# A change to a kernel

A Trainium2 kernel in raw Bass. Each change is traced through the code before it is run; then its result is given, and at the end why.

## The inputs

From the reference program:

~~~python
kernel_name = 'mk_cond_resid_d2_seqx_r2_80887e'
_drawn_inputs = setup_inputs
def setup_inputs(seed: int=0):
    np.random.seed(seed)
    _w = jnp.asarray
    def _rec_inputs():
        import jax
        import jax.numpy as jnp
        _rk = jax.random.key(seed)
        x = 0.5 + 0.2887 * jax.random.normal(jax.random.fold_in(_rk, 1), (2, 2048, 512), jnp.float32)
        _lenS = 2048 - jax.random.randint(jax.random.fold_in(_rk, 7), (2,), 0, max(1, 2048 // 4) + 1, jnp.int32)
        _lenS2 = 2048 - jax.random.randint(jax.random.fold_in(_rk, 8), (2,), 0, max(1, 2048 // 4) + 1, jnp.int32)
        condB_zX = jax.random.uniform(jax.random.fold_in(_rk, 11), (2,), jnp.float32, 0.0, 0.983423)
        condB_zY = jax.random.uniform(jax.random.fold_in(_rk, 12), (2,), jnp.float32, 0.0, 0.979075)
        condB_zR = jax.random.uniform(jax.random.fold_in(_rk, 13), (2,), jnp.float32, 0.0, 0.9968)
        itok_B_0_2 = jax.random.randint(jax.random.fold_in(_rk, 14), (2,), 0, 3, jnp.int32)
        return (x, condB_zX, condB_zY, condB_zR, itok_B_0_2)
    x, condB_zX, condB_zY, condB_zR, itok_B_0_2 = _rec_inputs()
    def _L0_cond_setup():
        import jax, jax.numpy as jnp
        import numpy as np
        key = jax.random.key(seed)
        k1, k2, k3, k4 = jax.random.split(key, 4)
        B, H, W = (64, 512, 512)
        return {'y': jax.random.uniform(k1, (B, H, W), dtype=jnp.float32), 'zX': jax.random.uniform(k2, (B, 1), dtype=jnp.float32), 'zY': jax.random.uniform(k3, (B, 1), dtype=jnp.float32), 'zR': jax.random.uniform(k4, (B, 1), dtype=jnp.float32), 'dx': 1, 'dy': 1}
    _L0_cond_all = _L0_cond_setup()
    _L0_cond_in = {k: v for k, v in _L0_cond_all.items() if k in ()}
    del _L0_cond_all
    def _L1_cond_setup():
        import jax, jax.numpy as jnp
        import numpy as np
        NEG_INF = -1e+30
        key = jax.random.key(seed)
        k1, k2, k3, k4, k5 = jax.random.split(key, 5)
        B, S, D, A = (16, 512, 512, 128)
        hidden = jax.random.normal(k1, (B, S, D), dtype=jnp.float32)
        W1 = jax.random.normal(k2, (D, A), dtype=jnp.float32) / np.sqrt(D)
        b1 = jax.random.normal(k3, (A,), dtype=jnp.float32) * 0.01
        v = jax.random.normal(k4, (A,), dtype=jnp.float32) / np.sqrt(A)
        prompt_type_ids = jax.random.randint(k5, (B,), 0, 3, dtype=jnp.int32)
        return {'hidden': hidden, 'W1': W1, 'b1': b1, 'v': v, 'prompt_type_ids': prompt_type_ids}
    _L1_cond_all = _L1_cond_setup()
    _L1_cond_in = {k: v for k, v in _L1_cond_all.items() if k in ('W1', 'b1', 'v')}
    del _L1_cond_all
    return {'x': x, 'condB_zX': condB_zX, 'condB_zY': condB_zY, 'condB_zR': condB_zR, 'itok_B_0_2': itok_B_0_2, 'L1_cond_W1': _L1_cond_in['W1'], 'L1_cond_b1': _L1_cond_in['b1'], 'L1_cond_v': _L1_cond_in['v']}
def setup_inputs(seed=0):
    import zlib
    import numpy as np
    out = dict(_drawn_inputs(seed))
    spreads = {}
    factors = {}
    for name, (base, spread) in spreads.items():
        noise = np.random.default_rng([zlib.crc32(name.encode()), seed]).standard_normal(out[name].shape)
        drawn = base * np.exp(spread * noise) if base else spread * noise
        out[name] = jnp.asarray(drawn.astype(out[name].dtype))
    for name, factor in factors.items():
        out[name] = (out[name] * factor).astype(out[name].dtype)
    return out
~~~

## The kernel

This version passes the check below. Parts that the changes do not touch are left out, as marked.

~~~python
from contextlib import ExitStack
import concourse.bass as bass
from concourse import mybir
NB = 2
S = 2048
D = 512
A = 128
P = 128
DC = D // P
R = P - 2
KG = 8
GB = 4
FULL = 2 * KG
REST = S - FULL * R
HALF = P // 2
PAIRS = NB * KG + 1
LAST = NB * FULL
TILES = LAST + 1
BIG = 1.0e30
V_MAX = 20.0
CLAMP = 80.0
XS = 4
OS = 7
WARM = 17
ORDER = (0, 2, 1, 3)
def build(nc, x, zX, zY, zR, itok, W1, b1, v, out):
    f32, i32 = mybir.dt.float32, mybir.dt.int32
    ALU, ACT = mybir.AluOpType, mybir.ActivationFunctionType
    ctx = ExitStack()
    with ctx:
        def sb(name, shape, dt=f32):
            return ctx.enter_context(nc.sbuf_tensor(name, shape, dt))
        def pb(name, shape):
            return ctx.enter_context(nc.psum_tensor(name, shape, f32))
        def sem(name):
            return ctx.enter_context(nc.semaphore(name))
        X1 = sb("X1", [P, TILES, D])
# ... lines 38 to 41 left out
        x1T = sb("x1T", [P, 2, DC, GB * P])
        outs = sb("outs", [P, OS, D])
        hT = sb("hT", [A, GB * P])
        M4 = sb("M4", [P, 2, GB, P])
        ident = sb("ident", [P, P])
        offd = sb("offd", [P, P])
        tri = sb("tri", [P, 3, P])
        maskT = sb("maskT", [P, 2, P])
        triC = sb("triC", [P, 2, P])
        onesC = sb("onesC", [P, 3, P])
        scl = sb("scl", [P, 2])
        bia = sb("bia", [P, 2])
        W1s = sb("W1s", [P, DC, A])
        b1s = sb("b1s", [A, 1])
        vs = sb("vs", [A, 1])
        vabs = sb("vabs", [A, 1])
# ... lines 58 to 60 left out
        one = sb("one", [P, 1])
        spare = sb("spare", [P, 1])
        cnti = sb("cnti", [P, FULL + 2], i32)
        cnt = sb("cnt", [P, FULL + 2])
        e = sb("e", [P, TILES])
        cs = sb("cs", [P, NB, FULL + 1])
        lc = sb("lc", [P, TILES])
        fac = sb("fac", [P, TILES])
# ... lines 69 to 75 left out
        fast = sb("fast", [P, NB])
# ... lines 77 to 79 left out
        XT = xs[:, :, :, :].rearrange("p a b d -> p (a b d)")
# ... lines 81 to 91 left out
        xps = pb("xps", [P, 2, D])
        tps = [pb(f"tps{k}", [P, D]) for k in range(2)]
        U = [pb(f"U{k}", [P, D]) for k in range(2)]
        hps = pb("hps", [P, D])
        sps = pb("sps", [P, D])
        LC = 64
# ... lines 98 to 103 left out
        s_msk = sem("s_msk")
# ... lines 105 to 107 left out
        s_v1 = sem("s_v1")
        s_bia = sem("s_bia")
# ... lines 110 to 114 left out
        s_ev = sem("s_ev")
        s_x1 = sem("s_x1")
        s_T = sem("s_T")
        s_xT = sem("s_xT")
        s_h = sem("s_h")
        s_hT = sem("s_hT")
        s_s = sem("s_s")
        s_e = sem("s_e")
        s_M = sem("s_M")
        s_cs = sem("s_cs")
        s_L = sem("s_L")
        s_lc = sem("s_lc")
        s_f = sem("s_f")
        s_c = sem("s_c")
        s_U = sem("s_U")
        s_o = sem("s_o")
# ... lines 131 to 142 left out
        def group(k):
            return (LAST,) if k == KG else tuple(range(GB * k, GB * k + GB))
        def in_order(j):
            return LAST if j == LAST else GB * (j // GB) + ORDER[j % GB]
        def place(i):
            k, b = divmod(i, GB)
            return b // 2, R * (2 * k + b % 2)
# ... lines 150 to 160 left out
        def _(sp):
            def load(p):
                to = xin[:, p % XS, :, :]
                if p >= XS:
                    sp.wait_ge(s_sq, p - XS + 1)
                    sp.wait_ge(s_xs, p - XS + 1)
                    sp.wait_ge(s_A, p - XS + 1)
                if p == PAIRS - 1:
                    for n in range(NB):
                        at = HALF * n
                        sp.dma_start(to[at:at + REST + 1, 0, :], x[n, S - REST - 1:S, :]).then_inc(s_x[p % XS][0], 16)
                        sp.dma_start(to[at + REST + 1:at + REST + 2, 0, :], x[n, S - 2:S - 1, :]).then_inc(s_x[p % XS][0], 16)
                    return
                for h, i in enumerate(tiles_of(p)):
                    n, r = place(i)
                    if r == 0:
                        sp.dma_start(to[2:P, h, :], x[n, 1:P - 1, :]).then_inc(s_x[p % XS][h], 16)
                        sp.dma_start(to[0:1, h, :], x[n, 1:2, :]).then_inc(s_x[p % XS][h], 16)
                        sp.dma_start(to[1:2, h, :], x[n, 0:1, :]).then_inc(s_x[p % XS][h], 16)
                    else:
                        sp.dma_start(to[:, h, :], x[n, r - 1:r - 1 + P, :]).then_inc(s_x[p % XS][h], 16)
            def store(j):
                i = in_order(j)
                src = outs[:, j % OS, :]
                sp.wait_ge(s_o, j + 1)
                if i == LAST:
                    for n in range(NB):
                        at = HALF * n + 1
                        sp.dma_start(out[n, S - REST:S, :], src[at:at + REST, :]).then_inc(s_store[j % OS], 16)
                else:
                    n, r = place(i)
                    sp.dma_start(out[n, r:r + R, :], src[1:R + 1, :]).then_inc(s_store[j % OS], 16)
            for p in range(XS):
                load(p)
            for k in range(KG + 1):
                for p in (2 * k + XS, 2 * k + XS + 1):
                    if p < PAIRS:
                        load(p)
                if k >= 1:
                    for m in range(GB):
                        store(GB * (k - 1) + m)
# ... lines 202 to 207 left out
        def _(act):
# ... lines 209 to 234 left out
            def keep_x1T(i):
                k = i // GB
                b = i - GB * k
                act.wait_ge(s_T, i + 1)
                if k >= 2:
                    act.wait_ge(s_h, k - 1)
                nc.scalar.activation(x1T[:, k % 2, :, b * P:(b + 1) * P],
                                     tps[i % 2][:, :].rearrange("p (c t) -> p c t", c=DC), ACT.Copy).then_inc(s_xT, 1)
            def tanh(k):
                w = P * len(group(k))
                act.wait_ge(s_h, k + 1)
                if k >= 1:
                    act.wait_ge(s_s, k)
                if k == 0:
                    act.wait_ge(s_w, 48)
                nc.scalar.activation(hT[:, 0:w], hps[:, 0:w], ACT.Tanh, bias=b1s[:, 0:1]).then_inc(s_hT, 1)
            def exp(k):
                i, w = GB * k, len(group(k))
                q = 1 if k == KG else 0
                act.wait_ge(s_s, k + 1)
                if k == 0:
                    act.wait_ge(s_bia, 2)
                nc.scalar.activation(e[:, i:i + w], sps[:, i:i + w], ACT.Exp,
                                     bias=bia[:, q:q + 1], scale=scl[:, q:q + 1]).then_inc(s_e, 1)
            def pair(p):
                if p < PAIRS:
                    x_scaled(p)
                    x_squared(p)
            pair(0)
            pair(1)
            pair(2)
            for k in range(KG + 1):
                for i in group(k):
                    keep_x1T(i)
                pair(2 * k + 3)
                tanh(k)
                pair(2 * k + 4)
                exp(k)
            act.wait_ge(s_fast, 1)
# ... lines 274 to 295 left out
        def _(pool):
            seq = [0]
            def link(ins):
                seq[0] += 1
                ins.then_inc(s_pool, 1)
                pool.wait_ge(s_pool, seq[0])
            def left_right(p):
                w = len(tiles_of(p))
                src, to = xs[:, p % 2, 0:w, :], lr[:, p % 3, 0:w, :]
                pool.wait_ge(s_xs, p + 1)
                if p >= 3:
                    pool.wait_ge(s_x1, p - 2)
                pool.tensor_tensor(to[:, :, 0:D:D - 1], src[:, :, 1:D - 1:D - 3], src[:, :, 1:D - 1:D - 3], ALU.add)
                pool.tensor_tensor(to[:, :, 1:D - 1], src[:, :, 0:D - 2], src[:, :, 2:D], ALU.add).then_inc(s_lr, 1)
            def add_lr(p):
                w = len(tiles_of(p))
                to = X1[:, 2 * p:2 * p + w, :]
                pool.wait_ge(s_ev, p + 1)
                pool.wait_ge(s_lr, p + 1)
                pool.tensor_tensor(to, to, lr[:, p % 3, 0:w, :], ALU.add).then_inc(s_x1, 1)
# ... lines 316 to 320 left out
            for side in (1, -1):
                link(pool.affine_select(out=offd[:, :], in_=offd[:, :], compare_op=ALU.not_equal, fill=1.0, base=side,
                                        pattern=[[-1, P]], channel_multiplier=1))
            pool.nop().then_inc(s_con, 1)
            def masks():
                link(pool.memset(scl[:, 0:1], 1.0))
                link(pool.affine_select(out=scl[:, 0:1], in_=scl[:, 0:1], compare_op=ALU.is_ge, fill=0.0, base=R,
                                        pattern=[[0, 1]], channel_multiplier=-1))
                link(pool.memset(scl[0:1, 0:1], 0.0))
                link(pool.memset(scl[:, 1:2], 0.0))
                for n in range(NB):
                    link(pool.memset(scl[HALF * n:HALF * n + REST, 1:2], 1.0))
                    link(pool.memset(scl[HALF * n:HALF * n + 1, 1:2], 0.0))
                    link(pool.memset(scl[HALF * n + REST:HALF * n + REST + 1, 1:2], 1.0))
                link(pool.memset(maskT[:, :, :], 1.0))
                link(pool.affine_select(out=maskT[:, 0, :], in_=maskT[:, 0, :], compare_op=ALU.is_ge, fill=0.0, base=0,
                                        pattern=[[1, P]], channel_multiplier=-1))
                link(pool.tensor_copy(maskT[:, 1, :], maskT[:, 0, :]))
                link(pool.memset(maskT[0:HALF, 1, HALF:P], 0.0))
                link(pool.tensor_copy(triC[:, :, :], maskT[:, :, :]))
                link(pool.memset(triC[0:1, :, 1:P], 0.0))
                link(pool.memset(triC[HALF:HALF + 1, 1, HALF + 1:P], 0.0))
                link(pool.tensor_copy(maskT[:, 0, 0:1], scl[:, 0:1]))
                link(pool.memset(onesC[:, :, :], 0.0))
                for q, (a, b) in enumerate(((1, P), (1, HALF), (HALF + 1, P))):
                    link(pool.tensor_copy(onesC[:, q, a:b], scl[:, 0:1].to_broadcast([P, b - a])))
                link(pool.iota(cnti[:, 0:FULL], pattern=[[R, FULL]], base=0, channel_multiplier=1))
                link(pool.iota(cnti[:, FULL:FULL + 2], pattern=[[-HALF, 2]], base=FULL * R, channel_multiplier=1))
                link(pool.tensor_copy(cnt[:, :], cnti[:, :]))
                link(pool.tensor_copy(cnt[HALF:P, FULL:FULL + 1], cnt[HALF:P, FULL + 1:FULL + 2]))
                link(pool.memset(cnt[0:1, :], 1.0))
                link(pool.memset(cs[:, :, 0:1], 0.0))
                pool.nop().then_inc(s_msk, 1)
# ... lines 354 to 356 left out
            left_right(2)
            masks()
            add_lr(1)
            for k in range(KG):
                if 2 * k + 3 < PAIRS:
                    left_right(2 * k + 3)
                add_lr(2 * k + 2)
                if 2 * k + 4 < PAIRS:
                    left_right(2 * k + 4)
                if 2 * k + 3 < PAIRS:
                    add_lr(2 * k + 3)
        @block.vector
        def _(dve):
            vec = nc.vector
            def chain(s):
                seq = [0]
                def link(ins):
                    seq[0] += 1
                    ins.then_inc(s, 1)
                    dve.wait_ge(s, seq[0])
                return link
            link = chain(s_dve)
            glink = [chain(s) for s in s_dg]
            def constants():
                dve.wait_ge(s_small, 48)
                for n in range(NB):
                    half = slice(HALF * n, HALF * (n + 1))
                    link(vec.tensor_copy(z[half, :, 2:3], z[half, :, n:n + 1]))
                link(vec.tensor_tensor(cdia[:, :], z[:, 0, :], z[:, 1, :], ALU.add))
                link(vec.scalar_tensor_tensor(out=cdia[:, :], in0=cdia[:, :], scalar=-2.0, in1=z[:, 2, :], op0=ALU.mult, op1=ALU.add))
                link(vec.tensor_scalar(cdia[:, :], cdia[:, :], 1.0, None, ALU.add))
                link(vec.tensor_scalar(nzR[:, :], z[:, 2, :], -1.0, None, ALU.mult))
                dve.wait_ge(s_con, 1)
            def tridiagonal(n):
                link(vec.tensor_scalar(tri[:, n, :], ident[:, :], cdia[:, n:n + 1], None, ALU.mult))
                vec.scalar_tensor_tensor(out=tri[:, n, :], in0=offd[:, :], scalar=z[:, 1, n:n + 1], in1=tri[:, n, :],
                                         op0=ALU.mult, op1=ALU.add).then_inc(s_tri, 1)
            def evict(p):
                w, n = len(tiles_of(p)), kind(p)
                dve.wait_ge(s_A, p + 1)
                dve.wait_ge(s_sq, p + 1)
                vec.scalar_tensor_tensor(out=X1[:, 2 * p:2 * p + w, :], in0=sq[:, p % 3, 0:w, :], scalar=nzR[:, n:n + 1],
                                         in1=xps[:, 0:w, :], op0=ALU.mult, op1=ALU.add).then_inc(s_ev, 1)
# ... lines 400 to 402 left out
            def biases():
                dve.wait_ge(s_v1, 1)
                dve.wait_ge(s_msk, 1)
                for q in range(2):
                    vec.tensor_scalar(bia[:, q:q + 1], scl[:, q:q + 1], sps[:, 511:512], -1.0, ALU.mult, ALU.mult).then_inc(s_bia, 1)
            def flags():
                dve.wait_ge(s_ti, 16)
                link(vec.tensor_copy(tf[:, :], ti[:, :]))
                link(vec.tensor_scalar(t[:, 0, :], tf[:, :], 0.0, None, ALU.is_equal))
                link(vec.tensor_scalar(t[:, 1, :], tf[:, :], 1.0, None, ALU.is_equal))
                link(vec.tensor_tensor(t[:, 2, :], t[:, 0, :], t[:, 1, :], ALU.add))
                link(vec.tensor_scalar(t[:, 2, :], t[:, 2, :], -1.0, 1.0, ALU.mult, ALU.add))
                for k, flag in enumerate((1, 0, 2)):
                    link(vec.tensor_scalar(allow[:, k, :], t[:, flag, :], -1.0, 1.0, ALU.mult, ALU.add))
                link(vec.tensor_scalar(pen[:, :, :], allow[:, :, :], BIG, -BIG, ALU.mult, ALU.add))
                link(vec.tensor_tensor(cslope[:, :], t[:, 0, :], t[:, 1, :], ALU.subtract))
                link(vec.tensor_scalar(cbase[:, :], t[:, 1, :], float(S + 1), None, ALU.mult))
                link(vec.scalar_tensor_tensor(out=cbase[:, :], in0=t[:, 2, :], scalar=float(S - 1), in1=cbase[:, :],
                                              op0=ALU.mult, op1=ALU.add))
                link(vec.tensor_scalar(fast[:, :], t[:, 0, :], 0.0, None, ALU.mult))
                link(vec.tensor_scalar(fast[:, :], fast[:, :], sps[:, 511:512], V_MAX, ALU.add, ALU.is_le))
                link(vec.tensor_tensor(fast[:, :], fast[:, :], t[:, 0, :], ALU.mult))
                vec.tensor_copy(fasti[:, :], fast[:, :]).then_inc(s_fast, 1)
            def first_carries():
                for n in range(NB):
                    i = 2 * n
                    dve.wait_ge(s_T, i + 1)
                    vec.memset(X1[0:1, i, :], 0.0).then_inc(s_c, 1)
            def carry(j):
                i = in_order(j)
                n, r = place(i)
                at, to = 0, i + 1 if i % 2 == 0 else i + GB - 1
                if r == R * (FULL - 1):
                    at, to = HALF * n, LAST
                dve.wait_ge(s_T, to + 1)
                dve.wait_ge(s_o, j + 1)
                vec.tensor_copy(X1[at:at + 1, to, :], outs[0:1, j % OS, :]).then_inc(s_c, 1)
            def weights(k):
                i, w = GB * k, len(group(k))
                dve.wait_ge(s_e, k + 1)
                if k >= 2:
                    dve.wait_ge(s_U, GB * (k - 1))
                if k == 0:
                    dve.wait_ge(s_msk, 1)
                mask = maskT[:, 1 if k == KG else 0, :].rearrange("p (o j) -> p o j", o=1).to_broadcast([P, w, P])
                each = e[:, i:i + w].rearrange("p (b o) -> p b o", o=1).to_broadcast([P, w, P])
                vec.tensor_tensor(M4[:, k % 2, 0:w, :], mask, each, ALU.mult).then_inc(s_M, 1)
                if k < KG:
                    for n in range(NB):
                        if k >= 1:
                            dve.wait_ge(s_cs, 2 * k)
                        vec.tensor_tensor_scan(cs[:, n, 2 * k + 1:2 * k + 3], one[:, 0:1].to_broadcast([P, 2]),
                                               e[:, i + 2 * n:i + 2 * n + 2], cs[:, n, 2 * k:2 * k + 1],
                                               ALU.mult, ALU.add).then_inc(s_cs, 1)
            def factors(k):
                i, w = GB * k, len(group(k))
                dve.wait_ge(s_L, k + 1)
                if k == KG:
                    vec.tensor_tensor(lc[:, i:i + 1], sps[:, LC + i:LC + i + 1], cnt[:, FULL:FULL + 1], ALU.mult).then_inc(s_lc, 1)
                else:
                    count = cnt[:, 2 * k:2 * k + 2].rearrange("p (o h) -> p o h", o=1).to_broadcast([P, NB, 2])
                    vec.tensor_tensor(lc[:, i:i + w].rearrange("p (n h) -> p n h", n=NB),
                                      sps[:, LC + i:LC + i + w].rearrange("p (n h) -> p n h", n=NB), count, ALU.mult).then_inc(s_lc, 1)
                dve.wait_ge(s_lc, k + 1)
                vec.reciprocal(fac[:, i:i + w], lc[:, i:i + w]).then_inc(s_f, 1)
            def output(j):
                i = in_order(j)
                dve.wait_ge(s_U, j + 1)
                dve.wait_ge(s_f, j // GB + 1)
                if j >= OS:
                    dve.wait_ge(s_store[j % OS], 16 * (j // OS))
                vec.scalar_tensor_tensor(out=outs[:, j % OS, :], in0=U[j % 2][:, :], scalar=fac[:, i:i + 1], in1=X1[:, i, :],
                                         op0=ALU.mult, op1=ALU.add).then_inc(s_o, 1)
                if j < LAST:
                    carry(j)
# ... lines 478 to 481 left out
            tridiagonal(2)
# ... lines 483 to 485 left out
            for k in range(KG + 1):
                j = GB * (k - 1)
                if 2 * k + 2 < PAIRS:
                    evict(2 * k + 2)
                if k == 0:
                    flags()
                    first_carries()
                else:
                    output(j)
                    output(j + 1)
                if 2 * k + 3 < PAIRS:
                    evict(2 * k + 3)
                weights(k)
                if k >= 1:
                    output(j + 2)
                    output(j + 3)
                factors(k)
            output(LAST)
# ... lines 504 to 608 left out
        def _(pe):
            mm = nc.tensor.matmul
            def stencil(p):
                n = kind(p)
                if p >= 1:
                    pe.wait_ge(s_ev, p)
                pe.wait_ge(s_tri, n + 1)
                for h, i in enumerate(tiles_of(p)):
                    x_there(pe, p, h)
                    last = mm(xps[:, h, :], tri[:, n, :], xin[:, p % XS, h, :], start=True, stop=True)
                last.then_inc(s_A, 1)
            def turn(i):
                pe.wait_ge(s_x1, i // 2 + 1)
                if i >= 2:
                    pe.wait_ge(s_xT, i - 1)
                for c in range(DC):
                    last = nc.tensor.transpose(tps[i % 2][:, c * P:(c + 1) * P], X1[:, i, c * P:(c + 1) * P], ident[:, :])
                last.then_inc(s_T, 1)
            def w1_product(k):
                w = P * len(group(k))
                pe.wait_ge(s_xT, group(k)[-1] + 1)
                if k >= 1:
                    pe.wait_ge(s_hT, k)
                else:
                    pe.wait_ge(s_w, 48)
                for c in range(DC):
                    last = mm(hps[:, 0:w], W1s[:, c, :], x1T[:, k % 2, c, 0:w], start=(c == 0), stop=(c == DC - 1))
                last.then_inc(s_h, 1)
            def scores(k):
                pe.wait_ge(s_hT, k + 1)
                if k >= 1:
                    pe.wait_ge(s_f, k)
                else:
                    pe.wait_ge(s_bia, 2)
                    pe.wait_ge(s_fast, 1)
                for b, i in enumerate(group(k)):
                    last = mm(sps[:, i:i + 1], hT[:, b * P:(b + 1) * P], vs[:, 0:1], start=True, stop=True)
                last.then_inc(s_s, 1)
            def lengths(k):
                i, w = GB * k, len(group(k))
                to = sps[:, LC + i:LC + i + w]
                pe.wait_ge(s_e, k + 1)
                pe.wait_ge(s_msk, 1)
                if k == KG:
                    pe.wait_ge(s_cs, 2 * KG)
                    mm(to, triC[:, 1, :], e[:, i:i + 1], start=True, stop=False)
                    mm(to, onesC[:, 1, :], cs[:, 0, FULL:FULL + 1], start=False, stop=False)
                    mm(to, onesC[:, 2, :], cs[:, 1, FULL:FULL + 1], start=False, stop=True).then_inc(s_L, 1)
                else:
                    pe.wait_ge(s_cs, 2 * (k + 1))
                    mm(to, triC[:, 0, :], e[:, i:i + w], start=True, stop=False)
                    mm(to, onesC[:, 0, :], cs[:, :, 2 * k:2 * k + 2], start=False, stop=True).then_inc(s_L, 1)
            def pooled(j):
                i, k = in_order(j), j // GB
                pe.wait_ge(s_M, k + 1)
                pe.wait_ge(s_c, j + 2 if j == LAST else j + 1)
                if j >= 2:
                    pe.wait_ge(s_o, j - 1)
                mm(U[j % 2][:, :], M4[:, k % 2, i - GB * k, :], X1[:, i, :], start=True, stop=True).then_inc(s_U, 1)
            pe.wait_ge(s_con, 1)
            for _ in range(WARM):
                mm(hps[:, 0:P], ident[:, :], ident[:, :], start=True, stop=True)
            stencil(0)
            stencil(1)
            pe.wait_ge(s_vabs, 1)
            pe.wait_ge(s_one, 1)
            mm(sps[:, 511:512], one[:, 0:1].to_broadcast([A, P]), vabs[:, :], start=True, stop=True).then_inc(s_v1, 1)
            for k in range(KG + 1):
                j = GB * (k - 1)
                tiles = group(k)
                for i in tiles[0:2]:
                    turn(i)
                if 2 * k + 2 < PAIRS:
                    stencil(2 * k + 2)
                for i in tiles[2:]:
                    turn(i)
# ... lines 685 to 687 left out
                w1_product(k)
                if 2 * k + 3 < PAIRS:
                    stencil(2 * k + 3)
                scores(k)
                if k >= 1:
# ... lines 693 to 695 left out
            pooled(LAST)
_INS = ["x", "condB_zX", "condB_zY", "condB_zR", "itok_B_0_2", "L1_cond_W1", "L1_cond_b1", "L1_cond_v"]
def kernel(**inputs):
# ... lines 699 to 703 left out
    for name in _INS:
        a = np.ascontiguousarray(inputs[name])
        arrays[f"in_{name}"] = a
        args.append(nc.dram_tensor(f"in_{name}", a.shape, mybir.dt.from_np(a.dtype), kind="ExternalInput").ap())
    out = nc.dram_tensor("out", (NB, S, D), mybir.dt.float32, kind="ExternalOutput").ap()
# ... lines 709 to 712 left out
~~~

## The check

Each version is built for the chip and then run in the instruction-level simulator with its race detector on. The run must end, and the outputs must be finite and agree with the reference within bounds. A version can fail by a data race, a semaphore race, a deadlock, NaN or inf, wrong values, a read of memory that it has not written, or a refusal by the build. The simulator fills memory that was never written with NaN and refuses most reads of bytes that still belong to an earlier tile.

## Change 1, to the kernel above

~~~diff
--- before.py
+++ after.py
@@ -20,9 +20,10 @@
 V_MAX = 20.0
 CLAMP = 80.0
 XS = 4
-OS = 7
+OS = 6
 WARM = 17
 ORDER = (0, 2, 1, 3)
+FILL = 8
 def build(nc, x, zX, zY, zR, itok, W1, b1, v, out):
     f32, i32 = mybir.dt.float32, mybir.dt.int32
     ALU, ACT = mybir.AluOpType, mybir.ActivationFunctionType
@@ -42,7 +43,9 @@
         x1T = sb("x1T", [P, 2, DC, GB * P])
         outs = sb("outs", [P, OS, D])
         hT = sb("hT", [A, GB * P])
+        hTz = sb("hTz", [A, P])
         M4 = sb("M4", [P, 2, GB, P])
+        Mz = sb("Mz", [P, P])
         ident = sb("ident", [P, P])
         offd = sb("offd", [P, P])
         tri = sb("tri", [P, 3, P])
@@ -64,7 +67,6 @@
         cnt = sb("cnt", [P, FULL + 2])
         e = sb("e", [P, TILES])
         cs = sb("cs", [P, NB, FULL + 1])
-        lc = sb("lc", [P, TILES])
         fac = sb("fac", [P, TILES])
         ti = sb("ti", [P, NB], i32)
         tf = sb("tf", [P, NB])
@@ -94,13 +96,14 @@
         U = [pb(f"U{k}", [P, D]) for k in range(2)]
         hps = pb("hps", [P, D])
         sps = pb("sps", [P, D])
-        LC = 64
+        LC, LN = 64, 128
         s_x = [[sem(f"s_x_slot{k}_{h}") for h in range(2)] for k in range(XS)]
         s_small = sem("s_small")
         s_ti = sem("s_ti")
         s_w = sem("s_w")
         s_one = sem("s_one")
         s_con = sem("s_con")
+        s_pat = sem("s_pat")
         s_msk = sem("s_msk")
         s_pool = sem("s_pool")
         s_tri = sem("s_tri")
@@ -118,12 +121,15 @@
         s_xT = sem("s_xT")
         s_h = sem("s_h")
         s_hT = sem("s_hT")
+        s_hz = sem("s_hz")
+        s_hzT = sem("s_hzT")
         s_s = sem("s_s")
         s_e = sem("s_e")
         s_M = sem("s_M")
         s_cs = sem("s_cs")
         s_L = sem("s_L")
         s_lc = sem("s_lc")
+        s_Lz = sem("s_Lz")
         s_f = sem("s_f")
         s_c = sem("s_c")
         s_U = sem("s_U")
@@ -141,7 +147,7 @@
         def kind(p):
             return 2 if p == PAIRS - 1 else p % 2
         def group(k):
-            return (LAST,) if k == KG else tuple(range(GB * k, GB * k + GB))
+            return tuple(range(GB * k, GB * k + GB))
         def in_order(j):
             return LAST if j == LAST else GB * (j // GB) + ORDER[j % GB]
         def place(i):
@@ -190,15 +196,16 @@
                 else:
                     n, r = place(i)
                     sp.dma_start(out[n, r:r + R, :], src[1:R + 1, :]).then_inc(s_store[j % OS], 16)
-            for p in range(XS):
+            for p in range(2 * XS):
                 load(p)
             for k in range(KG + 1):
-                for p in (2 * k + XS, 2 * k + XS + 1):
-                    if p < PAIRS:
-                        load(p)
-                if k >= 1:
-                    for m in range(GB):
-                        store(GB * (k - 1) + m)
+                j = GB * (k - 1)
+                for h in range(2):
+                    if 2 * k + 2 * XS + h < PAIRS:
+                        load(2 * k + 2 * XS + h)
+                    if k >= 1:
+                        store(j + 2 * h)
+                        store(j + 2 * h + 1)
             store(LAST)
             for q in range(OS):
                 sp.wait_ge(s_store[q], stored(q))
@@ -241,35 +248,68 @@
                 nc.scalar.activation(x1T[:, k % 2, :, b * P:(b + 1) * P],
                                      tps[i % 2][:, :].rearrange("p (c t) -> p c t", c=DC), ACT.Copy).then_inc(s_xT, 1)
             def tanh(k):
-                w = P * len(group(k))
                 act.wait_ge(s_h, k + 1)
                 if k >= 1:
                     act.wait_ge(s_s, k)
                 if k == 0:
                     act.wait_ge(s_w, 48)
-                nc.scalar.activation(hT[:, 0:w], hps[:, 0:w], ACT.Tanh, bias=b1s[:, 0:1]).then_inc(s_hT, 1)
+                nc.scalar.activation(hT[:, :], hps[:, :], ACT.Tanh, bias=b1s[:, 0:1]).then_inc(s_hT, 1)
+            def tanh_last():
+                act.wait_ge(s_hz, 1)
+                nc.scalar.activation(hTz[:, :], xps[:, 0, 0:P], ACT.Tanh, bias=b1s[:, 0:1]).then_inc(s_hzT, 1)
             def exp(k):
-                i, w = GB * k, len(group(k))
-                q = 1 if k == KG else 0
+                i = GB * k
                 act.wait_ge(s_s, k + 1)
                 if k == 0:
                     act.wait_ge(s_bia, 2)
-                nc.scalar.activation(e[:, i:i + w], sps[:, i:i + w], ACT.Exp,
-                                     bias=bia[:, q:q + 1], scale=scl[:, q:q + 1]).then_inc(s_e, 1)
+                nc.scalar.activation(e[:, i:i + GB], sps[:, i:i + GB], ACT.Exp,
+                                     bias=bia[:, 0:1], scale=scl[:, 0:1]).then_inc(s_e, 1)
+            def exp_last():
+                act.wait_ge(s_s, KG)
+                nc.scalar.activation(e[:, LAST:TILES], sps[:, LAST:TILES], ACT.Exp,
+                                     bias=bia[:, 1:2], scale=scl[:, 1:2]).then_inc(s_e, 1)
+            def weights(k):
+                act.wait_ge(s_e, k + 1)
+                if k >= 2:
+                    act.wait_ge(s_U, GB * (k - 1))
+                if k == 0:
+                    act.wait_ge(s_msk, 1)
+                for m in range(GB):
+                    i = in_order(GB * k + m)
+                    nc.scalar.activation(M4[:, k % 2, i - GB * k, :], maskT[:, 0, :], ACT.Copy, scale=e[:, i:i + 1]).then_inc(s_M, 1)
+            def weights_last():
+                act.wait_ge(s_e, KG + 1)
+                nc.scalar.activation(Mz[:, :], maskT[:, 1, :], ACT.Copy, scale=e[:, LAST:TILES]).then_inc(s_M, 1)
             def pair(p):
                 if p < PAIRS:
                     x_scaled(p)
                     x_squared(p)
-            pair(0)
-            pair(1)
-            pair(2)
-            for k in range(KG + 1):
-                for i in group(k):
-                    keep_x1T(i)
-                pair(2 * k + 3)
+            for p in range(3):
+                pair(p)
+            for i in (0, 1):
+                keep_x1T(i)
+            pair(3)
+            for i in (2, 3):
+                keep_x1T(i)
+            pair(4)
+            for k in range(KG):
+                pair(2 * k + 5)
                 tanh(k)
-                pair(2 * k + 4)
+                if k + 1 < KG:
+                    for i in group(k + 1)[0:2]:
+                        keep_x1T(i)
                 exp(k)
+                if k + 1 < KG:
+                    for i in group(k + 1)[2:4]:
+                        keep_x1T(i)
+                else:
+                    exp_last()
+                weights(k)
+                if k + 2 == KG:
+                    keep_x1T(LAST)
+                    tanh_last()
+                pair(2 * k + 6)
+            weights_last()
             act.wait_ge(s_fast, 1)
             short = [act.value_load(fasti[0:1, n:n + 1]) for n in range(NB)]
             for n in range(NB):
@@ -322,49 +362,42 @@
                 link(pool.affine_select(out=offd[:, :], in_=offd[:, :], compare_op=ALU.not_equal, fill=1.0, base=side,
                                         pattern=[[-1, P]], channel_multiplier=1))
             pool.nop().then_inc(s_con, 1)
-            def masks():
-                link(pool.memset(scl[:, 0:1], 1.0))
-                link(pool.affine_select(out=scl[:, 0:1], in_=scl[:, 0:1], compare_op=ALU.is_ge, fill=0.0, base=R,
-                                        pattern=[[0, 1]], channel_multiplier=-1))
-                link(pool.memset(scl[0:1, 0:1], 0.0))
-                link(pool.memset(scl[:, 1:2], 0.0))
-                for n in range(NB):
-                    link(pool.memset(scl[HALF * n:HALF * n + REST, 1:2], 1.0))
-                    link(pool.memset(scl[HALF * n:HALF * n + 1, 1:2], 0.0))
-                    link(pool.memset(scl[HALF * n + REST:HALF * n + REST + 1, 1:2], 1.0))
-                link(pool.memset(maskT[:, :, :], 1.0))
-                link(pool.affine_select(out=maskT[:, 0, :], in_=maskT[:, 0, :], compare_op=ALU.is_ge, fill=0.0, base=0,
+            link(pool.memset(scl[:, 0:1], 1.0))
+            link(pool.affine_select(out=scl[:, 0:1], in_=scl[:, 0:1], compare_op=ALU.is_ge, fill=0.0, base=R,
+                                    pattern=[[0, 1]], channel_multiplier=-1))
+            link(pool.memset(scl[0:1, 0:1], 0.0))
+            link(pool.memset(maskT[:, :, :], 1.0))
+            for q in range(2):
+                link(pool.affine_select(out=maskT[:, q, :], in_=maskT[:, q, :], compare_op=ALU.is_ge, fill=0.0, base=0,
                                         pattern=[[1, P]], channel_multiplier=-1))
-                link(pool.tensor_copy(maskT[:, 1, :], maskT[:, 0, :]))
-                link(pool.memset(maskT[0:HALF, 1, HALF:P], 0.0))
-                link(pool.tensor_copy(triC[:, :, :], maskT[:, :, :]))
-                link(pool.memset(triC[0:1, :, 1:P], 0.0))
-                link(pool.memset(triC[HALF:HALF + 1, 1, HALF + 1:P], 0.0))
-                link(pool.tensor_copy(maskT[:, 0, 0:1], scl[:, 0:1]))
-                link(pool.memset(onesC[:, :, :], 0.0))
-                for q, (a, b) in enumerate(((1, P), (1, HALF), (HALF + 1, P))):
-                    link(pool.tensor_copy(onesC[:, q, a:b], scl[:, 0:1].to_broadcast([P, b - a])))
-                link(pool.iota(cnti[:, 0:FULL], pattern=[[R, FULL]], base=0, channel_multiplier=1))
-                link(pool.iota(cnti[:, FULL:FULL + 2], pattern=[[-HALF, 2]], base=FULL * R, channel_multiplier=1))
-                link(pool.tensor_copy(cnt[:, :], cnti[:, :]))
-                link(pool.tensor_copy(cnt[HALF:P, FULL:FULL + 1], cnt[HALF:P, FULL + 1:FULL + 2]))
-                link(pool.memset(cnt[0:1, :], 1.0))
-                link(pool.memset(cs[:, :, 0:1], 0.0))
-                pool.nop().then_inc(s_msk, 1)
+            link(pool.iota(cnti[:, 0:FULL], pattern=[[R, FULL]], base=0, channel_multiplier=1))
+            link(pool.iota(cnti[:, FULL:FULL + 2], pattern=[[-HALF, 2]], base=FULL * R, channel_multiplier=1))
+            pool.nop().then_inc(s_pat, 1)
+            def sums(k):
+                for h in range(2):
+                    pool.wait_ge(s_e, k + 1)
+                    pool.wait_ge(s_cs, 2 * k + h + 1)
+                    q = 2 * k + h
+                    pool.tensor_tensor(cs[:, :, q + 1], cs[:, :, q], e[:, GB * k + h:GB * k + h + 3:2], ALU.add).then_inc(s_cs, 1)
             left_right(0)
             left_right(1)
             add_lr(0)
+            add_lr(1)
             left_right(2)
-            masks()
-            add_lr(1)
+            add_lr(2)
+            left_right(3)
+            left_right(4)
+            add_lr(3)
             for k in range(KG):
-                if 2 * k + 3 < PAIRS:
-                    left_right(2 * k + 3)
-                add_lr(2 * k + 2)
+                if 2 * k + 5 < PAIRS:
+                    left_right(2 * k + 5)
                 if 2 * k + 4 < PAIRS:
-                    left_right(2 * k + 4)
-                if 2 * k + 3 < PAIRS:
-                    add_lr(2 * k + 3)
+                    add_lr(2 * k + 4)
+                sums(k)
+                if 2 * k + 6 < PAIRS:
+                    left_right(2 * k + 6)
+                if 2 * k + 5 < PAIRS:
+                    add_lr(2 * k + 5)
         @block.vector
         def _(dve):
             vec = nc.vector
@@ -377,6 +410,27 @@
                 return link
             link = chain(s_dve)
             glink = [chain(s) for s in s_dg]
+            def masks():
+                dve.wait_ge(s_pat, 1)
+                link(vec.memset(scl[:, 1:2], 0.0))
+                for n in range(NB):
+                    link(vec.memset(scl[HALF * n:HALF * n + REST, 1:2], 1.0))
+                    link(vec.memset(scl[HALF * n:HALF * n + 1, 1:2], 0.0))
+                    link(vec.memset(scl[HALF * n + REST:HALF * n + REST + 1, 1:2], 1.0))
+                link(vec.memset(maskT[0:HALF, 1, HALF:P], 0.0))
+                link(vec.tensor_copy(triC[:, :, :], maskT[:, :, :]))
+                link(vec.memset(triC[0:1, :, 1:P], 0.0))
+                link(vec.memset(triC[HALF:HALF + 1, 1, HALF + 1:P], 0.0))
+                link(vec.tensor_copy(maskT[:, 0, 0:1], scl[:, 0:1]))
+                link(vec.memset(maskT[0:1, 0, 0:1], 1.0))
+                link(vec.memset(onesC[:, :, :], 0.0))
+                for q, (a, b) in enumerate(((1, P), (1, HALF), (HALF + 1, P))):
+                    link(vec.tensor_copy(onesC[:, q, a:b], scl[:, 0:1].to_broadcast([P, b - a])))
+                link(vec.tensor_copy(cnt[:, :], cnti[:, :]))
+                link(vec.tensor_copy(cnt[HALF:P, FULL:FULL + 1], cnt[HALF:P, FULL + 1:FULL + 2]))
+                link(vec.memset(cnt[0:1, :], 1.0))
+                vec.memset(cs[:, :, 0:1], 0.0).then_inc(s_cs, 1)
+                vec.nop().then_inc(s_msk, 1)
             def constants():
                 dve.wait_ge(s_small, 48)
                 for n in range(NB):
@@ -404,7 +458,7 @@
                 dve.wait_ge(s_v1, 1)
                 dve.wait_ge(s_msk, 1)
                 for q in range(2):
-                    vec.tensor_scalar(bia[:, q:q + 1], scl[:, q:q + 1], sps[:, 511:512], -1.0, ALU.mult, ALU.mult).then_inc(s_bia, 1)
+                    vec.tensor_scalar(bia[:, q:q + 1], scl[:, q:q + 1], U[0][:, 0:1], -1.0, ALU.mult, ALU.mult).then_inc(s_bia, 1)
             def flags():
                 dve.wait_ge(s_ti, 16)
                 link(vec.tensor_copy(tf[:, :], ti[:, :]))
@@ -420,7 +474,7 @@
                 link(vec.scalar_tensor_tensor(out=cbase[:, :], in0=t[:, 2, :], scalar=float(S - 1), in1=cbase[:, :],
                                               op0=ALU.mult, op1=ALU.add))
                 link(vec.tensor_scalar(fast[:, :], t[:, 0, :], 0.0, None, ALU.mult))
-                link(vec.tensor_scalar(fast[:, :], fast[:, :], sps[:, 511:512], V_MAX, ALU.add, ALU.is_le))
+                link(vec.tensor_scalar(fast[:, :], fast[:, :], U[0][:, 0:1], V_MAX, ALU.add, ALU.is_le))
                 link(vec.tensor_tensor(fast[:, :], fast[:, :], t[:, 0, :], ALU.mult))
                 vec.tensor_copy(fasti[:, :], fast[:, :]).then_inc(s_fast, 1)
             def first_carries():
@@ -434,37 +488,24 @@
                 at, to = 0, i + 1 if i % 2 == 0 else i + GB - 1
                 if r == R * (FULL - 1):
                     at, to = HALF * n, LAST
+                dve.wait_ge(s_U, j + 1)
                 dve.wait_ge(s_T, to + 1)
-                dve.wait_ge(s_o, j + 1)
-                vec.tensor_copy(X1[at:at + 1, to, :], outs[0:1, j % OS, :]).then_inc(s_c, 1)
-            def weights(k):
-                i, w = GB * k, len(group(k))
-                dve.wait_ge(s_e, k + 1)
-                if k >= 2:
-                    dve.wait_ge(s_U, GB * (k - 1))
-                if k == 0:
-                    dve.wait_ge(s_msk, 1)
-                mask = maskT[:, 1 if k == KG else 0, :].rearrange("p (o j) -> p o j", o=1).to_broadcast([P, w, P])
-                each = e[:, i:i + w].rearrange("p (b o) -> p b o", o=1).to_broadcast([P, w, P])
-                vec.tensor_tensor(M4[:, k % 2, 0:w, :], mask, each, ALU.mult).then_inc(s_M, 1)
-                if k < KG:
-                    for n in range(NB):
-                        if k >= 1:
-                            dve.wait_ge(s_cs, 2 * k)
-                        vec.tensor_tensor_scan(cs[:, n, 2 * k + 1:2 * k + 3], one[:, 0:1].to_broadcast([P, 2]),
-                                               e[:, i + 2 * n:i + 2 * n + 2], cs[:, n, 2 * k:2 * k + 1],
-                                               ALU.mult, ALU.add).then_inc(s_cs, 1)
+                vec.tensor_copy(X1[at:at + 1, to, :], U[j % 2][0:1, :]).then_inc(s_c, 1)
             def factors(k):
-                i, w = GB * k, len(group(k))
+                i = GB * k
                 dve.wait_ge(s_L, k + 1)
-                if k == KG:
-                    vec.tensor_tensor(lc[:, i:i + 1], sps[:, LC + i:LC + i + 1], cnt[:, FULL:FULL + 1], ALU.mult).then_inc(s_lc, 1)
-                else:
-                    count = cnt[:, 2 * k:2 * k + 2].rearrange("p (o h) -> p o h", o=1).to_broadcast([P, NB, 2])
-                    vec.tensor_tensor(lc[:, i:i + w].rearrange("p (n h) -> p n h", n=NB),
-                                      sps[:, LC + i:LC + i + w].rearrange("p (n h) -> p n h", n=NB), count, ALU.mult).then_inc(s_lc, 1)
+                if k == KG - 1:
+                    dve.wait_ge(s_Lz, 1)
+                count = cnt[:, 2 * k:2 * k + 2].rearrange("p (o h) -> p o h", o=1).to_broadcast([P, NB, 2])
+                vec.tensor_tensor(sps[:, LN + i:LN + i + GB].rearrange("p (n h) -> p n h", n=NB),
+                                  sps[:, LC + i:LC + i + GB].rearrange("p (n h) -> p n h", n=NB), count, ALU.mult).then_inc(s_lc, 1)
                 dve.wait_ge(s_lc, k + 1)
-                vec.reciprocal(fac[:, i:i + w], lc[:, i:i + w]).then_inc(s_f, 1)
+                vec.reciprocal(fac[:, i:i + GB], sps[:, LN + i:LN + i + GB]).then_inc(s_f, 1)
+            def factors_last():
+                dve.wait_ge(s_Lz, 1)
+                vec.tensor_tensor(sps[:, LN + LAST:LN + TILES], sps[:, LC + LAST:LC + TILES], cnt[:, FULL:FULL + 1], ALU.mult).then_inc(s_lc, 1)
+                dve.wait_ge(s_lc, KG + 1)
+                vec.reciprocal(fac[:, LAST:TILES], sps[:, LN + LAST:LN + TILES]).then_inc(s_f, 1)
             def output(j):
                 i = in_order(j)
                 dve.wait_ge(s_U, j + 1)
@@ -473,33 +514,38 @@
                     dve.wait_ge(s_store[j % OS], 16 * (j // OS))
                 vec.scalar_tensor_tensor(out=outs[:, j % OS, :], in0=U[j % 2][:, :], scalar=fac[:, i:i + 1], in1=X1[:, i, :],
                                          op0=ALU.mult, op1=ALU.add).then_inc(s_o, 1)
-                if j < LAST:
-                    carry(j)
+            masks()
             constants()
             tridiagonal(0)
             tridiagonal(1)
             evict(0)
-            tridiagonal(2)
             absolute()
             evict(1)
             biases()
-            for k in range(KG + 1):
+            evict(2)
+            flags()
+            evict(3)
+            first_carries()
+            tridiagonal(2)
+            for k in range(KG):
                 j = GB * (k - 1)
-                if 2 * k + 2 < PAIRS:
-                    evict(2 * k + 2)
-                if k == 0:
-                    flags()
-                    first_carries()
-                else:
-                    output(j)
-                    output(j + 1)
-                if 2 * k + 3 < PAIRS:
-                    evict(2 * k + 3)
-                weights(k)
+                if 2 * k + 4 < PAIRS:
+                    evict(2 * k + 4)
                 if k >= 1:
-                    output(j + 2)
-                    output(j + 3)
+                    for m in (0, 1):
+                        carry(j + m)
+                        output(j + m)
+                if 2 * k + 5 < PAIRS:
+                    evict(2 * k + 5)
+                if k >= 1:
+                    for m in (2, 3):
+                        carry(j + m)
+                        output(j + m)
                 factors(k)
+            factors_last()
+            for j in range(GB * (KG - 1), LAST):
+                carry(j)
+                output(j)
             output(LAST)
             def general(n):
                 lk = glink[n]
@@ -625,75 +671,101 @@
                     last = nc.tensor.transpose(tps[i % 2][:, c * P:(c + 1) * P], X1[:, i, c * P:(c + 1) * P], ident[:, :])
                 last.then_inc(s_T, 1)
             def w1_product(k):
-                w = P * len(group(k))
-                pe.wait_ge(s_xT, group(k)[-1] + 1)
+                pe.wait_ge(s_xT, GB * k + GB)
                 if k >= 1:
                     pe.wait_ge(s_hT, k)
                 else:
                     pe.wait_ge(s_w, 48)
                 for c in range(DC):
-                    last = mm(hps[:, 0:w], W1s[:, c, :], x1T[:, k % 2, c, 0:w], start=(c == 0), stop=(c == DC - 1))
+                    last = mm(hps[:, :], W1s[:, c, :], x1T[:, k % 2, c, :], start=(c == 0), stop=(c == DC - 1))
                 last.then_inc(s_h, 1)
+            def w1_last():
+                pe.wait_ge(s_xT, TILES)
+                pe.wait_ge(s_ev, PAIRS)
+                for c in range(DC):
+                    last = mm(xps[:, 0, 0:P], W1s[:, c, :], x1T[:, KG % 2, c, 0:P], start=(c == 0), stop=(c == DC - 1))
+                last.then_inc(s_hz, 1)
             def scores(k):
                 pe.wait_ge(s_hT, k + 1)
                 if k >= 1:
                     pe.wait_ge(s_f, k)
+                for b, i in enumerate(group(k)):
+                    last = mm(sps[:, i:i + 1], hT[:, b * P:(b + 1) * P], vs[:, 0:1], start=True, stop=True)
+                if k == KG - 1:
+                    pe.wait_ge(s_hzT, 1)
+                    last = mm(sps[:, LAST:TILES], hTz[:, :], vs[:, 0:1], start=True, stop=True)
+                last.then_inc(s_s, 1)
+            def lengths(k):
+                i = GB * k
+                to = sps[:, LC + i:LC + i + GB]
+                pe.wait_ge(s_e, KG + 1 if k == KG - 1 else k + 1)
+                pe.wait_ge(s_msk, 1)
+                pe.wait_ge(s_cs, 2 * k + 2)
+                mm(to, triC[:, 0, :], e[:, i:i + GB], start=True, stop=False)
+                mm(to, onesC[:, 0, :], cs[:, :, 2 * k:2 * k + 2], start=False, stop=True).then_inc(s_L, 1)
+            def lengths_last():
+                to = sps[:, LC + LAST:LC + TILES]
+                pe.wait_ge(s_cs, 2 * KG + 1)
+                mm(to, triC[:, 1, :], e[:, LAST:TILES], start=True, stop=False)
+                mm(to, onesC[:, 1, :], cs[:, 0, FULL:FULL + 1], start=False, stop=False)
+                mm(to, onesC[:, 2, :], cs[:, 1, FULL:FULL + 1], start=False, stop=True).then_inc(s_Lz, 1)
+            def pooled(j):
+                i, k = in_order(j), j // GB
+                pe.wait_ge(s_M, j + 1)
+                pe.wait_ge(s_c, j + 2 if j == LAST else j + 1)
+                if j >= 2:
+                    pe.wait_ge(s_o, j - 1)
                 else:
                     pe.wait_ge(s_bia, 2)
                     pe.wait_ge(s_fast, 1)
-                for b, i in enumerate(group(k)):
-                    last = mm(sps[:, i:i + 1], hT[:, b * P:(b + 1) * P], vs[:, 0:1], start=True, stop=True)
-                last.then_inc(s_s, 1)
-            def lengths(k):
-                i, w = GB * k, len(group(k))
-                to = sps[:, LC + i:LC + i + w]
-                pe.wait_ge(s_e, k + 1)
-                pe.wait_ge(s_msk, 1)
-                if k == KG:
-                    pe.wait_ge(s_cs, 2 * KG)
-                    mm(to, triC[:, 1, :], e[:, i:i + 1], start=True, stop=False)
-                    mm(to, onesC[:, 1, :], cs[:, 0, FULL:FULL + 1], start=False, stop=False)
-                    mm(to, onesC[:, 2, :], cs[:, 1, FULL:FULL + 1], start=False, stop=True).then_inc(s_L, 1)
-                else:
-                    pe.wait_ge(s_cs, 2 * (k + 1))
-                    mm(to, triC[:, 0, :], e[:, i:i + w], start=True, stop=False)
-                    mm(to, onesC[:, 0, :], cs[:, :, 2 * k:2 * k + 2], start=False, stop=True).then_inc(s_L, 1)
-            def pooled(j):
-                i, k = in_order(j), j // GB
-                pe.wait_ge(s_M, k + 1)
-                pe.wait_ge(s_c, j + 2 if j == LAST else j + 1)
-                if j >= 2:
-                    pe.wait_ge(s_o, j - 1)
-                mm(U[j % 2][:, :], M4[:, k % 2, i - GB * k, :], X1[:, i, :], start=True, stop=True).then_inc(s_U, 1)
+                weights = Mz[:, :] if j == LAST else M4[:, k % 2, i - GB * k, :]
+                mm(U[j % 2][:, :], weights, X1[:, i, :], start=True, stop=True).then_inc(s_U, 1)
+            def warm(count):
+                for _ in range(count):
+                    mm(hps[:, 0:P], ident[:, :], ident[:, :], start=True, stop=True)
             pe.wait_ge(s_con, 1)
-            for _ in range(WARM):
-                mm(hps[:, 0:P], ident[:, :], ident[:, :], start=True, stop=True)
+            warm(WARM)
             stencil(0)
+            warm(FILL)
             stencil(1)
             pe.wait_ge(s_vabs, 1)
             pe.wait_ge(s_one, 1)
-            mm(sps[:, 511:512], one[:, 0:1].to_broadcast([A, P]), vabs[:, :], start=True, stop=True).then_inc(s_v1, 1)
-            for k in range(KG + 1):
+            mm(U[0][:, 0:1], one[:, 0:1].to_broadcast([A, P]), vabs[:, :], start=True, stop=True).then_inc(s_v1, 1)
+            stencil(2)
+            for i in (0, 1):
+                turn(i)
+            stencil(3)
+            warm(FILL)
+            for i in (2, 3):
+                turn(i)
+            for k in range(KG):
                 j = GB * (k - 1)
-                tiles = group(k)
-                for i in tiles[0:2]:
-                    turn(i)
-                if 2 * k + 2 < PAIRS:
-                    stencil(2 * k + 2)
-                for i in tiles[2:]:
-                    turn(i)
+                w1_product(k)
+                if 2 * k + 4 < PAIRS:
+                    stencil(2 * k + 4)
+                if k + 1 < KG:
+                    for i in group(k + 1)[0:2]:
+                        turn(i)
                 if k >= 1:
                     pooled(j)
                     pooled(j + 1)
-                w1_product(k)
-                if 2 * k + 3 < PAIRS:
-                    stencil(2 * k + 3)
                 scores(k)
+                if k + 1 < KG:
+                    for i in group(k + 1)[2:4]:
+                        turn(i)
+                if 2 * k + 5 < PAIRS:
+                    stencil(2 * k + 5)
+                if k + 2 == KG:
+                    turn(LAST)
                 if k >= 1:
                     pooled(j + 2)
                     pooled(j + 3)
                 lengths(k)
-            pooled(LAST)
+                if k + 2 == KG:
+                    w1_last()
+            lengths_last()
+            for j in range(GB * (KG - 1), TILES):
+                pooled(j)
 _INS = ["x", "condB_zX", "condB_zY", "condB_zR", "itok_B_0_2", "L1_cond_W1", "L1_cond_b1", "L1_cond_v"]
 def kernel(**inputs):
     import numpy as np
~~~

### Trace

1. The hunks in order.
 - Constants: `OS` 7 to 6, `FILL = 8` new.
 - SBUF: `hTz`, `Mz` added; `lc` removed.
 - PSUM columns: `LN = 128` in bank `sps`. Semaphores `s_pat`, `s_hz`, `s_hzT`, `s_Lz` added.
 - `group(k)` loses its `(LAST,)` case.
 - SP: eight loads first, then loads and stores interleaved by halves.
 - ACT: `tanh_last` from `xps`, `exp_last`, `weights` moved from DVE to ACT with four `s_M` increments, loop of KG trips.
 - Pool: part of the masks, `s_pat`, `sums(k)` on `cs`, new `left_right`/`add_lr` order.
 - DVE: `masks`; the v bound read from `U[0]`; `carry` reads `U`; `factors` through `sps`; new order.
 - PE: `w1_last`, `lengths_last`, `pooled` waits on `s_M` at j + 1, new order.

2. Space and names. SBUF per partition: minus 2048 (outs) minus 132 (`lc`), plus 512 plus 512: smaller. PSUM stays 2+2+2+1+1 = 8 banks. `general` is partly left out, so whether it names `lc` or `group(KG)` cannot be settled. `stored(q)` is also unprinted.

3. Masks. Pool links every memset and select, then `pool.nop().then_inc(s_pat, 1)`. The Trainium skill's PSUM page warns that a nop is no completion signal. Here each earlier instruction has been waited for through `s_pool`, so the nop is safe. On DVE, only `vec.memset(cs[:, :, 0:1], 0.0)` is unlinked before the `s_msk` nop. Its readers use `s_cs`: `pool.wait_ge(s_cs, 2 * k + h + 1)` is at least 1. DVE start partitions are 0, 32, 64, 96, since REST = 2048 - 2016 = 32.

4. Can `s_cs` be met by different increments? DVE gives value 1; Pool's first add waits for 1, and add q waits for q + 1 and gives q + 2. The sequence is total. `cs` index q + 1 is there at value q + 2. `lengths(0)` reads indices 0, 1 and waits 2; `lengths(7)` reads 14, 15 and waits 16; `lengths_last` reads 16 and waits 17. For k = 3, h = 1, the slice `e[:, 13:16:2]` gives 13 and 15, image 0 and image 1, second half. Correct. The last slice ends at 32, inside 33.

5. Is the carry from `U` the right value? `triC` is copied first, then column 0 of `maskT[:, 0]` becomes `scl`, with rows 1 to 126 set, and `maskT[0:1, 0, 0:1]` becomes 1. Row 0 has scl = 0 and bia = 0, so e = 1. Row 0 of U is therefore the old carry plus the tile's weighted sum, where the old code added X1 row 0 in `output`. `outs` row 0 now counts the carry twice, but the store takes `src[1:R + 1]`, and for the last tile starts at 1 and 65. The value holds.

6. Who orders `carry`'s read of U against the next write? `pooled(j+2)` overwrites the bank. It waits `s_c` at j + 3, which is the increment of `carry(j)` (two first carries plus j + 1), and `s_o` at j + 1 for `output(j)`. For LAST the wait is 34 = 2 + 32. The write of X1 row 0 follows `s_T` at to + 1. For j = 30, i = 29, r = 126 * 15, to = 32: `turn(LAST)` is the 33rd increment. `output(j)` reads that row after `s_U`, whose matmul waited for the carry.

7. The v bound in `U[0]`. `biases` and `flags` read column 0 as a pointer scalar after `s_v1`. `pooled(0)` and `pooled(1)` wait `s_bia` 2 and `s_fast` 1. That closes the removed wait in `scores(0)`, because `sps` no longer holds the bound; `exp(0)` keeps `s_bia`.

8. Bank `sps`. `scores(k)` waits `s_f` at k, so DVE's reads and writes of LC and LN for k - 1 are over. `lengths(k)` waits `s_e` at k + 1; at k = 7 it waits 9, which covers `exp_last`. Does `lengths_last` meet `factors(7)` in the bank? `if k == KG - 1: dve.wait_ge(s_Lz, 1)` closes it. The product has one PSUM input and a 4-byte output, which VectorE may write. The reciprocal waits `s_lc` at k + 1.

9. ACT weights. `M4[k % 2]` is rewritten after `s_U` at 4(k - 1): at k = 2 that is four matmuls, all of group 0. They run in `in_order`, so `s_M` = j + 1 means the right tile. `weights(0)` waits `s_msk`; e is awaited through `s_e`. `Mz` comes with `s_M` 33, which `pooled(32)` awaits. Scale as a `[P, 1]` pointer is an operand the ScalarE page of the Trainium skill grants; the combination with Copy is not specifically refused there.

10. The last tile's scores. ACT at k = 6: `keep_x1T(32)` waits `s_T` 33 and `s_h` 7, and fills slot 0, last read by `w1_product(6)`. PE's `w1_last` reads slot KG % 2 = 0 after `s_xT` 33, and writes `xps` after `s_ev` 17. `tanh_last` waits `s_hz`; `scores(7)` waits `s_hzT` 1. The full-width `hps` and `hT` are written whole each trip.

11. Deadlock, start. PE: stencils 0, 1, bound, stencil 2 (ev 2), turns 0, 1 (x1 1), stencil 3 (ev 3), turns 2, 3 (x1 2). DVE: evict 0, 1, biases, evict 2, flags, evict 3, `first_carries` (T 3). Pool adds 0, 1 and 2 before `left_right(3)`. ACT: pair 3, keeps 2 and 3, pair 4. `left_right(4)` waits for pair 4, which needs turns 2, 3. No circle. `x_scaled` and `x_squared` are partly left out; slot reuse at three and two pairs has its consumers done in each case.

12. Middle trip k = 3. PE: w1 3, stencil 10 (ev 10, evict 9 of trip 2), turns 16, 17 (x1 9, `add_lr(8)` of trip 2), pooled 8, 9 (M 10 from `weights(2)`, c 10), scores 3 (f 3), turns 18, 19, stencil 11, pooled 10, 11, lengths 3. DVE: evict 10, carry/output 8, 9, evict 11, 10, 11, factors 3. Evict 11 needs pair 11, early in ACT's trip. Pool: `left_right(11)`, `add_lr(10)`, then `sums(3)` before lengths needs it. ACT's `weights(3)` waits U 8, produced in PE's trip 2. No cycle.

13. Trip k = 6 on PE: stencil 16 runs with tri 2, written before the DVE loop. `turn(32)` waits xT 31 and x1 17; ACT keeps 30 after `exp(6)`, already released by scores 6. `tanh_last` waits `w1_last`, behind lengths 6, which needs `s_e` 7 already given. The trip ends.

14. SP. `load(2k+8)` waits A 2k + 5, stencil 2k + 4 of the same trip, and `load(2k+9)` waits stencil 2k + 5. Output 14 needs store 8 at k = 4; SP issues it in trip 3, behind `load(14)`, whose wait is A 11, met in trip 3. Pair 16 loads at k = 4. With OS = 6, output j waits `16 * (j // 6)`; the double increment of tile 32 is slot 2's last.

15. Forecast. No fault appears on any printed line. The riskiest new access is `carry`'s direct read of `U[j % 2]`, closed by `pe.wait_ge(s_c, ...)` in `pooled`. Remaining doubt lies in the unprinted `general` parts, which may use `lc`, `group(KG)` or changed masks. A pass is expected.

Verdict before the run: it passes the check (chance of passing: 83 in 100).

### Result

The version passed the check. It also gave the right result on a Trainium2 chip.

## Why change 1 passed

A near version failed with a data race:

~~~text
PsumBankConflict: PSUM bank conflict (core 0): DVE READ(sps) and the earlier PE WRITE(sps) both use PSUM bank 7, partitions 0-31, and nothing orders them: the earlier instruction is PE instruction #315 and engine DVE is only synchronized with PE instructions through #312.
Prior Instruction I-3773 :  PE Matmult out=[dt.float32@sps_set+96:[[512, 128], [1, 1]]] in=[dt.float32@cs_set+33:[[34, 128], [1, 1]], dt.float32@onesC_set+256:[[384, 128], [1, 128]]] start_tensor_calc=False stop_tensor_calc=True tile_size=(128, 128) tile_position=(0, 0)  update:S[s_Lz]++1
[cut]
~~~

From that version to this one:

~~~diff
--- before.py
+++ after.py
@@ -423,4 +423,5 @@
                 link(vec.memset(triC[HALF:HALF + 1, 1, HALF + 1:P], 0.0))
                 link(vec.tensor_copy(maskT[:, 0, 0:1], scl[:, 0:1]))
+                link(vec.memset(maskT[0:1, 0, 0:1], 1.0))
                 link(vec.memset(onesC[:, :, :], 0.0))
                 for q, (a, b) in enumerate(((1, P), (1, HALF), (HALF + 1, P))):
@@ -494,4 +495,6 @@
                 i = GB * k
                 dve.wait_ge(s_L, k + 1)
+                if k == KG - 1:
+                    dve.wait_ge(s_Lz, 1)
                 count = cnt[:, 2 * k:2 * k + 2].rearrange("p (o h) -> p o h", o=1).to_broadcast([P, NB, 2])
                 vec.tensor_tensor(sps[:, LN + i:LN + i + GB].rearrange("p (n h) -> p n h", n=NB),
~~~

The easiest place to break is PSUM bank 7 (`sps`) at the end. PE issues `lengths(7)`, which gives `s_L` its eighth increment, then goes straight on to `lengths_last()`: three more matmuls into column 64 + 32 = 96 of the same bank. DVE's `factors(7)` waits for `s_L` 8 and then reads `sps` from column 92. Different columns do not help: by the Trainium skill's PSUM page the guard must go by bank and quadrant.

The line that holds is `if k == KG - 1: dve.wait_ge(s_Lz, 1)`. The near version lacked it. Its message names the matmul with output `sps_set+96` and update `s_Lz`, instruction #315, with DVE synchronized only through #312; the three instructions after #312, up to and including #315, fit the three matmuls of `lengths_last`. The DVE instruction is cut off; likely it is the first product of `factors(7)`. `factors_last` waits for `s_Lz` itself.

In the kernel before the change, `lengths(KG)` came after `scores(KG)`, whose `pe.wait_ge(s_f, k)` required `factors(7)` to be finished.

The near version also lacked `vec.memset(maskT[0:1, 0, 0:1], 1.0)`. From the code, its carry read from `U` would drop the old carry. The near version's effect on a chip is not run, though the PSUM page describes such collisions as a hardware error.

The trace in hindsight. The forecast was right. Step 8 decided it: it asked whether `lengths_last` meets `factors(7)` in the bank and closed this with the `s_Lz` wait, exactly the line the near version lacked. Step 5 covered the other added line, the corner of `maskT`. Step 15 ranked `carry`'s read of `U` as the riskiest access, while the near run broke in `sps`. The slot-reuse remark for `x_scaled` and `x_squared` in step 11 rested on left-out lines, as did the open doubts about `stored(q)` and `general`. The pass shows no fault from them on the inputs run; whether those inputs took the `general` branch is not shown. The chip run settles the doubt in step 9 about a pointer scale with `ACT.Copy`.

To carry over: when a tail step is moved directly behind another matmul group in one PSUM bank and quadrant, check that the reader of the first group also waits for the tail's matmuls, or that the tail waits for that reader, even at other columns, and look for the wait that the old order supplied.
